# A change to a kernel

A Trainium2 kernel in raw Bass. Each change is traced through the code before it is run; then its result is given, and at the end why.

## The inputs

From the reference program:

~~~python
kernel_name = 'mk_dlrm_tower_d1_rec_r8_9c14e2'
~~~

The reference program's inputs, by name, type and shape:

~~~text
r_dense_t: float32 [2048, 256]
ids: int32 [2048, 26]
tbl_0: float32 [1250, 64]
tbl_1: float32 [1000, 64]
tbl_2: float32 [12500, 64]
tbl_3: float32 [1250, 64]
tbl_4: float32 [125000, 64]
tbl_5: float32 [125000, 64]
tbl_6: float32 [125000, 64]
tbl_7: float32 [1000, 64]
tbl_8: float32 [12500, 64]
tbl_9: float32 [1000, 64]
tbl_10: float32 [1250, 64]
tbl_11: float32 [1250, 64]
tbl_12: float32 [12500, 64]
tbl_13: float32 [12500, 64]
tbl_14: float32 [1250, 64]
tbl_15: float32 [12500, 64]
tbl_16: float32 [12500, 64]
tbl_17: float32 [1250, 64]
tbl_18: float32 [1250, 64]
tbl_19: float32 [1250, 64]
tbl_20: float32 [1250, 64]
tbl_21: float32 [1250, 64]
tbl_22: float32 [1250, 64]
tbl_23: float32 [1250, 64]
tbl_24: float32 [1000, 64]
tbl_25: float32 [12500, 64]
W_top1: float32 [768, 512]
b_top1: float32 [512]
W_top2: float32 [512, 256]
b_top2: float32 [256]
W_top3: float32 [256, 1]
L0_rec_Wd: float32 [128, 256]
L0_rec_gd: float32 [128]
L0_rec_bd: float32 [128]
L0_rec_Ws: float32 [128, 64]
L0_rec_gs: float32 [128]
L0_rec_bs: float32 [128]
L0_rec_Wsi: float32 [32, 26]
L0_rec_gsi: float32 [32]
L0_rec_bsi: float32 [32]
L0_rec_Wl: float32 [512, 528]
L0_rec_gl: float32 [512]
L0_rec_bl: float32 [512]
~~~

## The kernel

This version passes the check below. Parts that the changes do not touch are left out, as marked.

~~~python
from contextlib import ExitStack
import numpy as np
import concourse.bass as bass
from concourse import mybir
F32 = mybir.dt.float32
F32R = mybir.dt.float32r
I32 = mybir.dt.int32
ALU = mybir.AluOpType
ACT = mybir.ActivationFunctionType
AX_X = mybir.AxisListType.X
P = 128
B = 2048
N_SP, D = 26, 64
D_DENSE = 256
E = 128
PROJ = 32
MAXD, USED = 512, 384
H1, H2 = 512, 256
EPS = 1e-5
TILE = 128
TILES = B // TILE
BLK = TILE // 2
CHUNKS = BLK * N_SP // P
GROUPS = [range(c, min(c + 4, CHUNKS)) for c in range(0, CHUNKS, 4)]
BANK = 512
SPB = BANK // PROJ
MIX_BANKS = BLK // SPB
QUAD = 4
OTHERS = QUAD + 1
ZCOLS = OTHERS + QUAD * PROJ
QUADS = TILE // QUAD
QPK = PROJ // 4
STEPS = QPK + 1
Y_PART = [0, 1, 2, 0]
ZBANKS = 4
ZBATCH = [3, 3, 2]
ZDVE = [1, 1, 1]
ZDVE_TILE = sum(n > 0 for n in ZDVE)
COLS = [("gd", 1), ("bd", 1), ("gsi_p", 1), ("bsi_p", 1), ("gsi_q", STEPS), ("bsi_q", STEPS), ("gl", 3), ("bl", 3),
        ("b1", 4), ("b2", 2)]
def chunk_windows():
    out, at = [], 0
    for c in range(CHUNKS):
        first, last = c * P // N_SP, (c * P + P - 1) // N_SP
        while first <= last:
            bank = first // SPB
            end = min(last + 1, (bank + 1) * SPB)
            n = max(end - first, 3)
            start = min(first, (bank + 1) * SPB - n)
            out.append((c, start, n, bank, at))
            at += n
            first = end
    return out, at
WINDOWS, WIN_COLS = chunk_windows()
def tower(nc, io):
    with ExitStack() as ctx:
        def sb(name, shape, dt=F32):
            return ctx.enter_context(nc.sbuf_tensor(name, shape, dt))
        def sem(name):
            return ctx.enter_context(nc.semaphore(name))
        bank_a, bank_b, bank_c, bank_d = (
            ctx.enter_context(nc.psum_tensor(f"bank_{n}", [P, BANK], F32)) for n in "abcd")
        bank_z = ctx.enter_context(nc.psum_tensor("bank_z", [P, ZBANKS, BANK], F32))
        ident = sb("ident", [P, P])
        ones = sb("ones", [P, P])
        eps = sb("eps", [P, 1])
        ids_all = sb("ids_all", [P, TILES * 2 * CHUNKS], I32)
# ... lines 68 to 75 left out
        wsi_b = sb("wsi_b", [P, WIN_COLS, PROJ])
        wsi_n = sb("wsi_n", [N_SP, PROJ])
        bs_row = sb("bs_row", [N_SP, E])
        y_bias = sb("y_bias", [P, PROJ])
        wl = sb("wl", [P, STEPS, MAXD])
        fold_w = sb("fold_w", [P, STEPS, 65])
        mask_a = sb("mask_a", [P, 64])
        mask_b = sb("mask_b", [P, STEPS, 64])
        cols = sb("cols", [P, sum(n for _, n in COLS)])
        w1 = sb("w1", [P, 5, H1])
        w2 = sb("w2", [P, 4, H2])
        w3 = sb("w3", [P, 2])
# ... lines 88 to 94 left out
        dense_t = sb("dense_t", [P, 2, B])
# ... lines 96 to 98 left out
        rows = [sb(f"rows{i}", [P, CHUNKS, 2 * D]) for i in range(2)]
        rows_t = sb("rows_t", [P, CHUNKS, P])
        scaled = sb("scaled", [P, CHUNKS, 2 * D])
        row_var = sb("row_var", [P, 2 * CHUNKS])
        row_std = sb("row_std", [P, 2 * CHUNKS])
        row_r = sb("row_r", [P, 2 * CHUNKS])
        mixed = sb("mixed", [P, 2, 2, BANK], F32R)
        y = sb("y", [P, 3, 2, BANK])
        y_sq = sb("y_sq", [P, 2, 2, BANK])
        y_var = sb("y_var", [P, MIX_BANKS, 2 * SPB])
# ... lines 109 to 115 stand in the diff
        l_r = sb("l_r", [P, 1])
        z_row = sb("z_row", [P, USED])
        z_t = sb("z_t", [P, 3, TILE])
        h1 = sb("h1", [P, 4, TILE])
        h2 = sb("h2", [P, 2, TILE])
        x_row = sb("x_row", [P, 4, E])
        x_var = sb("x_var", [P, TILES])
        x_std = sb("x_std", [P, TILES])
        x_r = sb("x_r", [P, TILES])
        out_row = sb("out_row", [1, B])
# ... lines 126 to 134 left out
        turned = sem("turned")
        turned_kept = sem("turned_kept")
        gram_done = sem("gram_done")
        quad_done = sem("quad_done")
# ... lines 139 to 142 left out
        mix_done = sem("mix_done")
        mix_hi = sem("mix_hi")
        mix_lo = sem("mix_lo")
# ... lines 146 to 151 left out
        r_ready = sem("r_ready")
        x_placed = sem("x_placed")
        z_done = sem("z_done")
        z_kept_act = sem("z_kept_act")
        z_kept_dve = sem("z_kept_dve")
        sumx_placed = sem("sumx_placed")
        l_done = sem("l_done")
        l_var_done = sem("l_var_done")
        l_std_done = sem("l_std_done")
        l_r_done = sem("l_r_done")
        z_scaled = sem("z_scaled")
        z_turned = sem("z_turned")
        z_kept = sem("z_kept")
        h1_done, h1_kept, h2_done, h2_kept, out_done, out_kept = (
            sem(n) for n in ("h1_done", "h1_kept", "h2_done", "h2_kept", "out_done", "out_kept"))
# ... lines 167 to 172 stand in the diff
            n = per_bank * ZBANKS * QUAD
            out = []
# ... lines 175 to 204 stand in the diff
            def step(ins, name=None):
                count[0] += 1
                ins.then_inc(prep, 1)
                if name:
                    assert name not in prep_at
                    prep_at[name] = count[0]
                dve.wait_ge(prep, count[0])
            v = nc.vector
            step(v.memset(eps[:], EPS))
# ... lines 214 to 216 left out
            step(v.tensor_scalar(means[:, 0:1], means[:, 0:1], -1.0 / E, None, ALU.mult))
            step(v.tensor_scalar(ws_t[:], ws_t[:], means[:, 0:1], None, ALU.add), "ws_centred")
            step(v.memset(gram[:], 0.0))
            step(v.tensor_tensor(gs_row[:], ws_t[:], gs_row[:], ALU.mult))
# ... lines 221 to 223 left out
            step(v.tensor_copy(ws_e[:], bank_a[:, 0:P]), "ws_e")
            step(v.tensor_reduce(means[0:N_SP, 0:1], wsi_n[:], AX_X, ALU.add))
            step(v.tensor_scalar(means[0:N_SP, 0:1], means[0:N_SP, 0:1], -1.0 / PROJ, None, ALU.mult))
            step(v.tensor_scalar(wsi_n[:], wsi_n[:], means[0:N_SP, 0:1], None, ALU.add), "wsi_n")
            step(v.tensor_reduce(means[:, 0:2], wd_t[:], AX_X, ALU.add))
            step(v.tensor_scalar(means[:, 0:2], means[:, 0:2], -1.0 / E, None, ALU.mult))
# ... lines 230 to 233 left out
            for blk in range(2):
                half = slice(blk * D, (blk + 1) * D)
                step(v.tensor_scalar(gram[half, half], bank_b[half, half], 1.0 / E, None, ALU.mult),
                     "gram" if blk else None)
            dve.wait_ge(pe_prep, 3)
            step(v.tensor_copy(y_bias[:], bank_c[:, 0:PROJ]), "y_bias")
            for j in range(4):
                four = slice(4 * j, 4 * j + 4)
                dve.wait_ge(act_prep, j + 1)
                step(v.reciprocal(x_r[:, four], x_std[:, four]))
                if j:
                    dve.wait_ge(pe_prep, 3 + 4 + j)
                step(v.tensor_tensor(x_row[:], bank_z[:, j, :].rearrange("b (t e) -> b t e", t=4),
                                     x_r[:, four].rearrange("b (t o) -> b t o", o=1).broadcast_to([P, 4, E]),
                                     ALU.mult), f"x_row{j}")
                dve.wait_ge(pe_prep, 3 + 4 + j + 1)
                step(v.tensor_scalar(x_t[:, j * BANK:(j + 1) * BANK], bank_m[j % 2][:], col["gd"], col["bd"],
                                     ALU.mult, ALU.add), f"x{j}")
            dve.wait_ge(s_wsi, 16)
            m = means[:, 0:WIN_COLS]
            step(v.tensor_reduce(m, wsi_b[:], AX_X, ALU.add))
            step(v.tensor_scalar(m, m, -1.0 / PROJ, None, ALU.mult))
# ... lines 256 to 264 stand in the diff
                fw = fold_w[:, :, 0:64]
                step(v.tensor_tensor(fw, mask_a[:].rearrange("p (o n) -> p o n", o=1).broadcast_to([P, STEPS, 64]),
                                     bq.broadcast_to([P, STEPS, 64]), ALU.mult))
                step(v.scalar_tensor_tensor(out=fw, in0=mask_b[:], scalar=col["bsi_p"], in1=fw, op0=ALU.mult, op1=ALU.add))
                step(v.tensor_scalar(fold_w[:, :, 64:65], bq, col["bsi_p"], float(E), ALU.mult, ALU.mult), "fold_w")
                step(v.tensor_scalar(col["gsi_q"], col["gsi_q"], col["gsi_p"], None, ALU.mult))
                dve.wait_ge(pe_prep, 16)
                for t in range(STEPS):
                    step(v.tensor_scalar(wl[:, t, :], wl[:, t, :], col["gsi_q"][:, t:t + 1], None, ALU.mult))
                step(v.tensor_scalar(wl[3 * PROJ:P, QPK, :], bank_d[0:PROJ, :], col["gsi_p"][0:PROJ, :], None, ALU.mult))
                step(v.tensor_copy(wl[32:33, STEPS - 1, :], bank_d[32:33, :]))
                step(v.tensor_copy(wl[64:65, STEPS - 1, :], bank_d[64:65, :]))
                m = means[:, 0:STEPS]
                step(v.tensor_reduce(m, wl[:], AX_X, ALU.add))
                step(v.tensor_scalar(m, m, -1.0 / MAXD, None, ALU.mult))
                for t in range(STEPS):
                    step(v.tensor_scalar(wl[:, t, :], wl[:, t, :], m[:, t:t + 1], None, ALU.add))
                dve.wait_ge(pe_prep, 17)
                step(v.tensor_tensor(b1[:], bank_a[:, 0:4], col["b1"], ALU.add))
# ... lines 284 to 297 stand in the diff
                    if inter or j >= 2:
                        dve.wait_ge(y_done, 8 * t + 2 * j - 2)
                    for blk in range(2):
                        own, other = slice(D * blk, D * (blk + 1)), slice(D * (1 - blk), D * (2 - blk))
                        ins = v.tensor_tensor(mixed[other, j % 2, blk, :], bank_m[j % 2][own, :],
                                              mixed[own, j % 2, blk, :].bitcast(F32), ALU.subtract)
                    ins.then_inc(mix_lo, 1)
                def keep_y(j):
                    for blk in range(2):
                        dve.wait_ge(y_done, 8 * t + 2 * j + blk + 1)
                        if j == 3:
                            dve.wait_ge(y_squared, 4 * t + 1)
                            dve.wait_ge(r_ready, 4 * t + 1)
                        elif inter:
                            dve.wait_ge(y_squared, 4 * t)
                            dve.wait_ge(r_ready, 4 * t)
                        v.tensor_tensor(
                            y[:, Y_PART[j], blk, :].rearrange("e (s p) -> e s p", p=PROJ),
                            bank_g[blk][:].rearrange("e (s p) -> e s p", p=PROJ),
                            y_bias[:].rearrange("e (o p) -> e o p", o=1).broadcast_to([P, SPB, PROJ]),
                            ALU.add).then_inc(y_kept, 1)
                def y_mean_square(j):
                    dve.wait_ge(y_squared, 4 * t + j + 1)
                    if inter:
# ... lines 322 to 328 stand in the diff
                    v.reciprocal(y_r[:, j, :], y_std[:, j, :]).then_inc(y_r_done, 1)
                    dve.wait_ge(y_r_done, 4 * t + j + 1)
                    if inter:
                        dve.wait_ge(z_done, 3 * t)
                    for blk in range(2):
                        quad = blk * (QUADS // 2) + j * (SPB // QUAD)
                        ins = v.tensor_tensor(
                            r_vec[:, quad:quad + SPB // QUAD, OTHERS:ZCOLS].rearrange("e g (s p) -> e g s p", p=PROJ),
                            y[:, Y_PART[j], blk, :].rearrange("e (g s p) -> e g s p", g=SPB // QUAD, p=PROJ),
# ... lines 338 to 357 stand in the diff
                    v.reciprocal(row_r[:], row_std[:]).then_inc(rstd_done, 1)
                    dve.wait_ge(rstd_done, t + 1)
                    dve.wait_ge(var_done, t + 1)
                    for g in range(len(GROUPS)):
                        a, b = GROUPS[g][0], GROUPS[g][-1] + 1
                        v.tensor_tensor(scaled[:, a:b, :].rearrange("p c (a d) -> p (c a) d", d=D),
                                        rows[par][:, a:b, :].rearrange("p c (a d) -> p (c a) d", d=D),
# ... lines 365 to 400 stand in the diff
            for dst, src in ((ids_all, "ids"), (row_base, "row_base")):
                sp.dma_start(dst[:], io[src]).then_inc(s_ids, 16)
            for dst, src in ((ws_t, "ws_t"), (gs_row, "gs_row"), (ident, "ident"), (cols, "cols"),
                             (wd_t, "wd_t"), (wsi_n, "wsi_n"), (bs_row, "bs_row")):
                sp.dma_start(dst[:], io[src]).then_inc(s_small, 16)
            sp.dma_start(dense_t[:], io["dense_t"]).then_inc(s_dense, 16)
            sp.dma_start(wsi_b[:], io["wsi_b"]).then_inc(s_wsi, 16)
            for dst, src in ((wl, "wl"), (mask_a, "mask_a"), (mask_b, "mask_b")):
                sp.dma_start(dst[:], io[src]).then_inc(s_wl, 16)
            for dst, src in ((w1, "w1"), (w2, "w2"), (w3, "w3")):
                sp.dma_start(dst[:], io[src]).then_inc(s_top, 16)
            sp.wait_ge(out_kept, TILES)
            sp.dma_start(io["out"].rearrange("b o -> o b"), out_row[:]).then_inc(stored, 16)
            sp.wait_ge(stored, 16)
# ... lines 415 to 426 stand in the diff
                pool.wait_ge(ids_ready, t + 1)
                pool.sem_inc(ids_seen, 1)
                for n in range(2 * CHUNKS):
                    c, blk = divmod(n, 2)
                    nc.gpsimd.indirect_dma_start(
                        rows[par][:, c, D * blk:D * (blk + 1)], None, io["table"],
                        bass.IndirectOffsetOnAxis(ap=ids[par][:, n:n + 1], axis=0)).then_inc(gathered[par], 16)
            over_tiles(pool, gather)
        @block.tensor
        def _(pe):
            pe.wait_ge(s_small, 16 * 7)
            pe.wait_ge(prep, prep_at["ws_centred"])
            pe.transpose(bank_a[:, 0:P], ws_t[:], ident[:]).then_inc(pe_prep, 1)
# ... lines 440 to 442 left out
            pe.matmul(bank_c[:, 0:PROJ], bs_row[:], wsi_n[:], start=True, stop=True).then_inc(pe_prep, 1)
            pe.wait_ge(s_dense, 16)
            pe.wait_ge(prep, prep_at["wd_centred"])
            for j in range(4):
                for n in range(4):
                    first = (4 * j + n) * TILE
                    for i in range(2):
                        mm = pe.matmul(bank_z[:, j, n * E:(n + 1) * E], dense_t[:, i, first:first + TILE], wd_t[:, i, :],
                                       start=(i == 0), stop=(i == 1))
                mm.then_inc(pe_prep, 1)
            for j in range(4):
# ... lines 454 to 458 left out
                for n in range(4):
                    mm = pe.transpose(bank_m[j % 2][:, n * TILE:(n + 1) * TILE], x_row[:, n, :], ident[:])
                mm.then_inc(pe_prep, 1)
            for j in range(4):
                pe.wait_ge(prep, prep_at[f"x{j}"])
                pe.matmul(bank_z[:, j, :], ones[:], x_t[:, j * BANK:(j + 1) * BANK], start=True, stop=True)\
                    .then_inc(pe_prep, 1)
            pe.wait_ge(prep, prep_at["end"])
            pe.wait_ge(act_prep, 8)
            def prepare_rest():
                pe.wait_ge(prep, prep_at["fold_w"])
                pe.wait_ge(mix_lo, 4)
                for t in range(STEPS):
                    mm = pe.matmul(bank_d[0:65, :], fold_w[:, t, :], wl[:, t, :], start=(t == 0), stop=(t == STEPS - 1))
                mm.then_inc(pe_prep, 1)
                pe.wait_ge(s_top, 16 * 3)
                for k in range(4):
                    for c in range(3):
# ... lines 477 to 483 stand in the diff
                    mm.then_inc(turned, 1)
                def gram_product(g):
                    pe.wait_ge(turned_kept, 4 * t + g + 1)
                    if g == 0 and inter:
                        pe.wait_ge(y_kept, 8 * t)
                    if g >= 2:
                        pe.wait_ge(quad_done, 4 * t + g - 1)
                    for n, c in enumerate(GROUPS[g]):
# ... lines 492 to 510 stand in the diff
                    for n in range(per_bank * ZBANKS):
                        mm = pe.matmul(bank_z[:, n // per_bank, (n % per_bank) * ZCOLS:(n % per_bank + 1) * ZCOLS],
                                       r_vec[:, first + n, OTHERS:ZCOLS], r_vec[:, first + n, :], start=True, stop=True)
# ... lines 514 to 545 stand in the diff
                        o = (s0 - j * SPB) * PROJ
                        mm = pe.matmul(bank_m[j % 2][:, o:o + k * PROJ], scaled[:, c, :], wsi_b[:, w0:w0 + k, :],
                                       start=(n == 0), stop=(n == len(wins) - 1), skip_group_check=True)
                    mm.then_inc(mix_done, 1)
                def project(j):
                    pe.wait_ge(mix_lo, 4 * t + j + 1)
                    for blk in range(2):
                        if j == 0:
                            pe.wait_ge(quad_done, 4 * (t + 1))
                        else:
                            pe.wait_ge(y_kept, 8 * t + 2 * (j - 1) + blk + 1)
# ... lines 557 to 628 stand in the diff
        def _(act):
            act.wait_ge(prep, prep_at["constants"])
            for j in range(4):
                act.wait_ge(pe_prep, 4 + j)
                for n in range(4):
                    t = 4 * j + n
                    ins = nc.scalar.activation(y_sq[:, j // 2, j % 2, n * E:(n + 1) * E], bank_z[:, j, n * E:(n + 1) * E],
                                               ACT.Square, accum_out=x_var[:, t:t + 1])
                ins.then_inc(x_squared, 1)
                act.wait_ge(x_squared, j + 1)
                nc.scalar.activation(x_std[:, 4 * j:4 * j + 4], x_var[:, 4 * j:4 * j + 4], ACT.Sqrt, bias=eps[:],
                                     scale=1.0 / E).then_inc(act_prep, 1)
            for j in range(4):
                act.wait_ge(pe_prep, 12 + j)
# ... lines 643 to 662 stand in the diff
                    nc.scalar.activation(y_std[:, j, :], y_var[:, j, :], ACT.Sqrt, bias=eps[:], scale=1.0 / PROJ)\
                        .then_inc(y_std_done, 1)
                def keep_high(j):
                    act.wait_ge(mix_done, 4 * t + j + 1)
                    if inter or j >= 2:
                        act.wait_ge(y_done, 8 * t + 2 * j - 2)
                    for blk in range(2):
# ... lines 670 to 751 stand in the diff
def laid_out(x):
    f32 = np.float32
    tables = [np.asarray(x[f"tbl_{f}"]) for f in range(N_SP)]
    first_row = np.cumsum([0] + [t.shape[0] for t in tables])[:-1]
    feature = (np.arange(CHUNKS * P) % N_SP).reshape(CHUNKS, P)
    ids = np.asarray(x["ids"]).reshape(TILES, 2, CHUNKS, P).transpose(3, 0, 2, 1)
    wsi = np.asarray(x["L0_rec_Wsi"])
    wsi_b = np.zeros((P, WIN_COLS, PROJ), f32)
# ... lines 760 to 764 left out
    lin = np.asarray(x["L0_rec_Wl"])
    gsi, bsi = np.asarray(x["L0_rec_gsi"]), np.asarray(x["L0_rec_bsi"])
    wl = np.zeros((P, STEPS, MAXD), f32)
    gsi_q = np.ones((P, STEPS), f32)
    bsi_q = np.zeros((P, STEPS), f32)
    mask_a = np.zeros((P, 64), f32)
    mask_b = np.zeros((P, STEPS, 64), f32)
    for k in range(4):
        quarter = slice(PROJ * k, PROJ * (k + 1))
        mask_a[quarter, 0:PROJ] = np.eye(PROJ, dtype=f32)
        for t in range(QPK):
            q = QPK * k + t
# ... lines 777 to 779 left out
            for p in range(q + 1, PROJ):
                wl[PROJ * k + p, t] = lin[:, (p + 1) * p // 2 + q + 1]
    for p in range(PROJ):
        wl[p, QPK] = lin[:, (p + 1) * p // 2]
    mask_b[0:PROJ, QPK, PROJ] = 1.0
    cols = {
# ... lines 786 to 788 left out
        "gl": column(np.asarray(x["L0_rec_gl"])[:USED], 3), "bl": column(np.asarray(x["L0_rec_bl"])[:USED], 3),
# ... lines 790 to 792 left out
    top1 = np.concatenate([top1[:USED], top1[MAXD:]])
    dense_t = np.asarray(x["r_dense_t"]).T
    ws = np.asarray(x["L0_rec_Ws"])
    arrays = {
# ... lines 797 to 799 left out
        "ident": np.eye(P, dtype=f32),
# ... lines 801 to 803 left out
        "wsi_n": wsi.T, "wsi_b": wsi_b, "wl": wl, "mask_a": mask_a, "mask_b": mask_b,
        "wd_t": np.asarray(x["L0_rec_Wd"]).T.reshape(2, P, E).transpose(1, 0, 2),
        "dense_t": dense_t.reshape(2, P, B).transpose(1, 0, 2),
        "cols": np.concatenate([cols[name] for name, _ in COLS], axis=1),
        "w1": top1.reshape(5, P, H1).transpose(1, 0, 2),
        "w2": np.asarray(x["W_top2"]).reshape(4, P, H2).transpose(1, 0, 2),
        "w3": column(x["W_top3"], 2),
# ... lines 811 to 823 left out
~~~

## The check

Each version is built for the chip and then run in the instruction-level simulator with its race detector on. The run must end, and the outputs must be finite and agree with the reference within bounds. A version can fail by a data race, a semaphore race, a deadlock, NaN or inf, wrong values, a read of memory that it has not written, or a refusal by the build. The simulator fills memory that was never written with NaN and refuses most reads of bytes that still belong to an earlier tile.

## Change 1, to the kernel above

~~~diff
--- before.py
+++ after.py
@@ -109,7 +109,7 @@
         y_std = sb("y_std", [P, MIX_BANKS, 2 * SPB])
         y_r = sb("y_r", [P, MIX_BANKS, 2 * SPB])
         r_vec = sb("r_vec", [P, QUADS, ZCOLS])
-        zd = [sb(f"zd{i}", [P, STEPS, TILE]) for i in range(2)]
+        zd = sb("zd", [P, STEPS, TILE])
         l_sq = sb("l_sq", [P, MAXD])
         l_var = sb("l_var", [P, 1])
         l_std = sb("l_std", [P, 1])
@@ -167,6 +167,7 @@
         stored = sem("stored")
         bank_g = [bank_b, bank_c]
         bank_m = [bank_a, bank_d]
+        bank_l = bank_z[:, 0, :]
         def z_moves(batch):
             per_bank = ZBATCH[batch]
             first = sum(ZBATCH[:batch]) * ZBANKS * QUAD
@@ -175,30 +176,29 @@
             for j in range(QUAD):
                 src = bank_z[PROJ * j:PROJ * (j + 1), :, 0:per_bank * ZCOLS]
                 src = src.rearrange("p n (g c) -> p n g c", c=ZCOLS)
-                def to(par, k, t0, t1, j=j):
-                    v = zd[par][PROJ * k:PROJ * (k + 1), t0:t1, first:first + n]
+                def to(k, t0, t1, j=j):
+                    v = zd[PROJ * k:PROJ * (k + 1), t0:t1, first:first + n]
                     return v.rearrange("p t (n g j) -> p n g j t", n=ZBANKS, j=QUAD)[:, :, :, j, :]
                 for k in range(4):
                     c = OTHERS + PROJ * j + QPK * k
-                    out.append((lambda par, k=k, to=to: to(par, k, 0, QPK), src[:, :, :, c:c + QPK]))
-                out.append((lambda par, to=to: to(par, 0, QPK, STEPS), src[:, :, :, j:j + 1]))
-                out.append((lambda par, to=to: to(par, 3, QPK, STEPS), src[:, :, :, QUAD:QUAD + 1]))
+                    out.append((to(k, 0, QPK), src[:, :, :, c:c + QPK]))
+                out.append((to(0, QPK, STEPS), src[:, :, :, j:j + 1]))
+                out.append((to(3, QPK, STEPS), src[:, :, :, QUAD:QUAD + 1]))
             cut = 6 * (QUAD - ZDVE[batch])
             return out[:cut], out[cut:]
         prep_at = {}
         block = ctx.enter_context(nc.Block())
         def over_tiles(eng, body, between=lambda: None):
-            body(0, 0, True, False, False, False)
+            body(0, 0, True, False, False)
             between()
-            body(1, 1, True, True, False, False)
-            body(2, 0, True, True, True, False)
-            body(3, 1, True, True, True, True)
+            body(1, 1, True, True, False)
+            body(2, 0, True, True, True)
+            body(3, 1, True, True, True)
             with eng.Fori(2, TILES // 2) as i:
-                body(i * 2, 0, True, True, True, True)
-                body(i * 2 + 1, 1, True, True, True, True)
-            body(TILES, 0, False, True, True, True)
-            body(TILES + 1, 1, False, False, True, True)
-            body(TILES + 2, 0, False, False, False, True)
+                body(i * 2, 0, True, True, True)
+                body(i * 2 + 1, 1, True, True, True)
+            body(TILES, 0, False, True, True)
+            body(TILES + 1, 1, False, False, True)
         @block.vector
         def _(dve):
             count = [0]
@@ -256,9 +256,8 @@
             step(v.tensor_tensor(wsi_b[:], wsi_b[:],
                                  m.rearrange("p (w o) -> p w o", o=1).broadcast_to([P, WIN_COLS, PROJ]), ALU.add))
             step(v.memset(r_vec[:, :, QUAD:OTHERS], 1.0))
-            for i in range(2):
-                step(v.memset(zd[i][:, STEPS - 1, :], 0.0))
-                step(v.memset(zd[i][64:65, STEPS - 1, :], 1.0), "end" if i else None)
+            step(v.memset(zd[:, STEPS - 1, :], 0.0))
+            step(v.memset(zd[64:65, STEPS - 1, :], 1.0), "end")
             def prepare_rest():
                 dve.wait_ge(s_wl, 16 * 3)
                 bq = col["bsi_q"].rearrange("p (t o) -> p t o", o=1)
@@ -284,14 +283,15 @@
                 for c in range(3):
                     step(v.tensor_scalar(w1[:, c, :], w1[:, c, :], col["gl"][:, c:c + 1], None, ALU.mult),
                          "rest" if c == 2 else None)
-            def tile_work(t, par, load, inter, lin, top):
+            def tile_work(t, par, load, inter, top):
                 def keep_z(batch):
-                    moves = z_moves(batch)[1]
-                    if not moves:
+                    if not ZDVE[batch]:
                         return
                     dve.wait_ge(z_done, 3 * (t - 1) + batch + 1)
-                    for to, src in moves:
-                        ins = v.tensor_copy(to(1 - par), src)
+                    if batch == 0 and top:
+                        dve.wait_ge(l_done, t - 1)
+                    for to, src in z_moves(batch)[1]:
+                        ins = v.tensor_copy(to, src)
                     ins.then_inc(z_kept_dve, 1)
                 def keep_low(j):
                     dve.wait_ge(mix_hi, 4 * t + j + 1)
@@ -322,7 +322,7 @@
                         dve.wait_ge(y_std_done, 4 * (t - 1) + j + 1)
                     v.tensor_reduce(y_var[:, j, :], y_sq[:, j % 2, :, :].rearrange("e a (s p) -> e (a s) p", p=PROJ),
                                     AX_X, ALU.add).then_inc(y_var_done, 1)
-                def y_scale(j):
+                def y_scale(t, j, inter):
                     dve.wait_ge(y_std_done, 4 * t + j + 1)
                     if inter:
                         dve.wait_ge(r_ready, 4 * (t - 1) + j + 1)
@@ -338,20 +338,33 @@
                             y_r[:, j, blk * SPB:(blk + 1) * SPB].rearrange("e (g s o) -> e g s o", s=QUAD, o=1)
                             .broadcast_to([P, SPB // QUAD, QUAD, PROJ]), ALU.mult)
                     ins.then_inc(r_ready, 1)
-                if load:
-                    for g in range(len(GROUPS)):
-                        dve.wait_ge(gram_done, 4 * t + g + 1)
-                        if inter:
-                            dve.wait_ge(mix_done, 4 * t)
-                        a, b = GROUPS[g][0], GROUPS[g][-1] + 1
-                        v.tensor_tensor(scaled[:, a:b, :],
-                                        bank_g[g % 2][:, 0:(b - a) * P].rearrange("p (c n) -> p c n", n=P),
-                                        rows[par][:, a:b, :], ALU.mult).then_inc(quad_done, 1)
+                def square_form(g):
+                    dve.wait_ge(gram_done, 4 * t + g + 1)
+                    if inter:
+                        dve.wait_ge(mix_done, 4 * t)
+                    a, b = GROUPS[g][0], GROUPS[g][-1] + 1
+                    v.tensor_tensor(scaled[:, a:b, :],
+                                    bank_g[g % 2][:, 0:(b - a) * P].rearrange("p (c n) -> p c n", n=P),
+                                    rows[par][:, a:b, :], ALU.mult).then_inc(quad_done, 1)
+                if load:
+                    square_form(0)
+                    square_form(1)
+                if inter:
+                    y_scale(t - 1, 3, top)
+                if load:
+                    square_form(2)
+                    square_form(3)
+                if inter:
+                    keep_z(0)
+                if load:
                     dve.wait_ge(quad_done, 4 * (t + 1))
                     if inter:
                         dve.wait_ge(row_std_done, t)
                     v.tensor_reduce(row_var[:], scaled[:].rearrange("p c (a d) -> p (c a) d", d=D), AX_X, ALU.add)\
                         .then_inc(var_done, 1)
+                if inter:
+                    keep_z(1)
+                if load:
                     dve.wait_ge(row_std_done, t + 1)
                     if inter:
                         dve.wait_ge(rows_scaled, 4 * t)
@@ -365,36 +378,29 @@
                                         row_r[:, 2 * a:2 * b].rearrange("p (n o) -> p n o", o=1)
                                         .broadcast_to([P, 2 * (b - a), D]), ALU.mult).then_inc(rows_scaled, 1)
                 if inter:
-                    if lin:
-                        dve.wait_ge(l_done, t - 2)
-                    keep_z(0)
-                if lin:
-                    dve.wait_ge(l_std_done, t - 1)
-                    if top:
-                        dve.wait_ge(z_scaled, t - 2)
-                    v.reciprocal(l_r[:], l_std[:]).then_inc(l_r_done, 1)
-                if inter:
-                    keep_z(1)
+                    keep_z(2)
                 if load:
                     keep_low(0)
-                if inter:
-                    keep_z(2)
-                if load:
                     keep_low(1)
                     keep_y(0)
                     keep_low(2)
                     y_mean_square(0)
                     keep_y(1)
-                    y_scale(0)
+                    y_scale(t, 0, inter)
                     keep_low(3)
                     y_mean_square(1)
                     keep_y(2)
-                    y_scale(1)
+                    y_scale(t, 1, inter)
                     y_mean_square(2)
                     keep_y(3)
-                    y_scale(2)
+                if inter:
+                    dve.wait_ge(l_std_done, t)
+                    if top:
+                        dve.wait_ge(z_scaled, t - 1)
+                    v.reciprocal(l_r[:], l_std[:]).then_inc(l_r_done, 1)
+                if load:
+                    y_scale(t, 2, inter)
                     y_mean_square(3)
-                    y_scale(3)
             over_tiles(dve, tile_work, prepare_rest)
         @block.sync
         def _(sp):
@@ -415,12 +421,12 @@
         @block.gpsimd
         def _(pool):
             pool.wait_ge(s_ids, 32)
-            def gather(t, par, load, inter, lin, top):
+            def gather(t, par, load, inter, top):
                 if not load:
                     return
-                if lin:
+                if top:
                     pool.wait_ge(rows_scaled, len(GROUPS) * (t - 1))
-                if lin:
+                if top:
                     pool.wait_ge(gathered[par], (t - par) * (16 * CHUNKS))
                 nc.gpsimd.tensor_tensor(ids[par][:], ids_all[:, bass.ds(t * (2 * CHUNKS), 2 * CHUNKS)],
                                         row_base[:], ALU.add).then_inc(ids_ready, 1)
@@ -477,7 +483,7 @@
                         mm = pe.matmul(bank_a[:, k:k + 1], w1[:, c, k * P:(k + 1) * P], col["bl"][:, c:c + 1],
                                        start=(c == 0), stop=(c == 2))
                 mm.then_inc(pe_prep, 1)
-            def tile_work(t, par, load, inter, lin, top):
+            def tile_work(t, par, load, inter, top):
                 def turn(g):
                     for n, c in enumerate(GROUPS[g]):
                         mm = pe.transpose(bank_z[:, g, n * P:(n + 1) * P], rows[par][:, c, :], ident[:])
@@ -492,19 +498,21 @@
                         mm = pe.matmul(bank_g[g % 2][:, n * P:(n + 1) * P], rows_t[:, c, :], gram[:],
                                        start=True, stop=True)
                     mm.then_inc(gram_done, 1)
-                def z_banks_free(batch):
-                    pe.wait_ge(z_kept_act, 3 * (t - 1) + batch)
-                    if ZDVE[batch - 1]:
-                        pe.wait_ge(z_kept_dve, ZDVE_TILE * (t - 1) + sum(n > 0 for n in ZDVE[:batch]))
+                def z_banks_free(batches):
+                    pe.wait_ge(z_kept_act, 3 * (t - 1) + batches)
+                    if any(ZDVE[:batches]):
+                        pe.wait_ge(z_kept_dve, ZDVE_TILE * (t - 1) + sum(n > 0 for n in ZDVE[:batches]))
                 def interact(batch):
                     if batch == 0:
-                        pe.wait_ge(r_ready, 4 * t)
+                        pe.wait_ge(r_ready, 4 * (t - 1) + 3)
                         pe.wait_ge(x_placed, t)
                         if load:
                             pe.wait_ge(turned_kept, 4 * (t + 1))
-                        else:
-                            z_banks_free(0)
+                        elif top:
+                            pe.wait_ge(z_kept, t - 1)
                     else:
+                        if batch == 1:
+                            pe.wait_ge(r_ready, 4 * t)
                         z_banks_free(batch)
                     per_bank = ZBATCH[batch]
                     first = sum(ZBATCH[:batch]) * ZBANKS
@@ -514,32 +522,26 @@
                     mm.then_inc(z_done, 1)
                 def linear(steps):
                     if steps[0] == 0:
-                        pe.wait_ge(z_kept_act, 3 * (t - 1))
-                        if ZDVE_TILE:
-                            pe.wait_ge(z_kept_dve, ZDVE_TILE * (t - 1))
-                        pe.wait_ge(sumx_placed, t - 1)
+                        z_banks_free(3)
+                        pe.wait_ge(sumx_placed, t)
                         pe.wait_ge(prep, prep_at["rest"])
-                        if load:
-                            pe.wait_ge(mix_lo, 4 * t)
-                        elif top:
-                            pe.wait_ge(z_kept, t - 2)
                     for s in steps:
-                        mm = pe.matmul(bank_d[:], zd[par][:, s, :], wl[:, s, :], start=(s == 0), stop=(s == STEPS - 1))
+                        mm = pe.matmul(bank_l, zd[:, s, :], wl[:, s, :], start=(s == 0), stop=(s == STEPS - 1))
                     if steps[-1] == STEPS - 1:
                         mm.then_inc(l_done, 1)
+                def turn_z():
+                    pe.wait_ge(z_scaled, t)
+                    for c in range(3):
+                        mm = pe.transpose(bank_l[:, c * P:(c + 1) * P], z_row[:, c * P:(c + 1) * P], ident[:])
+                    mm.then_inc(z_turned, 1)
                 def mix(j):
                     if j == 0:
                         pe.wait_ge(rows_scaled, 4 * (t + 1))
-                        if inter:
-                            pe.wait_ge(mix_lo, 4 * t)
-                        if top:
-                            pe.wait_ge(out_kept, t - 2)
-                    elif j == 1:
-                        if lin:
-                            pe.wait_ge(z_kept, t - 1)
-                        elif inter:
-                            pe.wait_ge(mix_lo, 4 * t)
-                    else:
+                    if j < 2 and inter:
+                        pe.wait_ge(mix_lo, 4 * t)
+                    if j == 1 and top:
+                        pe.wait_ge(out_kept, t - 1)
+                    if j >= 2:
                         pe.wait_ge(mix_lo, 4 * t + j - 1)
                     wins = [w for w in WINDOWS if w[3] == j]
                     for n, (c, s0, k, _, w0) in enumerate(wins):
@@ -557,72 +559,77 @@
                         pe.matmul(bank_g[blk][:], proj_hi[:], mixed[:, j % 2, blk, :], start=True, stop=False)
                         pe.matmul(bank_g[blk][:], proj_lo[:], mixed[:, j % 2, blk, :], start=False, stop=True)\
                             .then_inc(y_done, 1)
-                def first_layer():
-                    pe.wait_ge(z_kept, t - 2)
-                    if load:
-                        pe.wait_ge(mix_lo, 4 * t)
-                    else:
-                        pe.wait_ge(out_kept, t - 3)
-                    dense = [dense_t[:, i, bass.ds((t - 3) * TILE, TILE)] for i in range(2)]
-                    for k in range(4):
+                def first_layer(part):
+                    if part == 0:
+                        pe.wait_ge(z_kept, t - 1)
+                        if load:
+                            pe.wait_ge(mix_lo, 4 * t)
+                        else:
+                            pe.wait_ge(out_kept, t - 2)
+                    dense = [dense_t[:, i, bass.ds((t - 2) * TILE, TILE)] for i in range(2)]
+                    for k in (2 * part, 2 * part + 1):
                         for c in range(5):
-                            mm = pe.matmul(bank_a[:, k * TILE:(k + 1) * TILE], w1[:, c, k * P:(k + 1) * P],
+                            mm = pe.matmul(bank_d[:, k * TILE:(k + 1) * TILE], w1[:, c, k * P:(k + 1) * P],
                                            z_t[:, c, :] if c < 3 else dense[c - 3], start=(c == 0), stop=(c == 4))
-                    mm.then_inc(h1_done, 1)
+                    if part == 1:
+                        mm.then_inc(h1_done, 1)
                 def second_layer():
-                    pe.wait_ge(h1_kept, t - 2)
+                    pe.wait_ge(h1_kept, t - 1)
                     for k in range(2):
                         for c in range(4):
-                            mm = pe.matmul(bank_a[:, k * TILE:(k + 1) * TILE], w2[:, c, k * P:(k + 1) * P], h1[:, c, :],
+                            mm = pe.matmul(bank_d[:, k * TILE:(k + 1) * TILE], w2[:, c, k * P:(k + 1) * P], h1[:, c, :],
                                            start=(c == 0), stop=(c == 3))
                     mm.then_inc(h2_done, 1)
                 def third_layer():
-                    pe.wait_ge(h2_kept, t - 2)
+                    pe.wait_ge(h2_kept, t - 1)
                     for c in range(2):
-                        mm = pe.matmul(bank_a[0:1, 0:TILE], w3[:, c:c + 1], h2[:, c, :], start=(c == 0), stop=(c == 1))
+                        mm = pe.matmul(bank_d[0:1, 0:TILE], w3[:, c:c + 1], h2[:, c, :], start=(c == 0), stop=(c == 1))
                     mm.then_inc(out_done, 1)
-                if top:
-                    first_layer()
                 if load:
                     pe.wait_ge(gathered[par], (t - par + 2) * (16 * CHUNKS))
-                    if lin:
-                        z_banks_free(0)
+                    if top:
+                        pe.wait_ge(z_kept, t - 1)
                     for g in range(len(GROUPS)):
                         turn(g)
-                if lin:
-                    linear(range(0, 4))
-                if load:
                     gram_product(0)
                     gram_product(1)
                 if top:
-                    second_layer()
+                    first_layer(0)
                 if load:
                     gram_product(2)
                     gram_product(3)
                 if inter:
                     interact(0)
-                if lin:
-                    linear(range(4, STEPS))
+                if top:
+                    first_layer(1)
+                if inter:
+                    interact(1)
+                if top:
+                    second_layer()
+                if inter:
+                    interact(2)
                 if top:
                     third_layer()
-                if inter:
-                    interact(1)
                 if load:
                     mix(0)
-                if lin:
-                    pe.wait_ge(z_scaled, t - 1)
-                    for c in range(3):
-                        mm = pe.transpose(bank_d[:, c * P:(c + 1) * P], z_row[:, c * P:(c + 1) * P], ident[:])
-                    mm.then_inc(z_turned, 1)
-                if inter:
-                    interact(2)
-                if load:
                     mix(1)
+                if inter:
+                    linear(range(0, 3))
+                if load:
                     project(0)
                     mix(2)
+                if inter:
+                    linear(range(3, 6))
+                if load:
                     project(1)
                     mix(3)
+                if inter:
+                    linear(range(6, STEPS))
+                if load:
                     project(2)
+                if inter:
+                    turn_z()
+                if load:
                     project(3)
             over_tiles(pe, tile_work, prepare_rest)
         @block.scalar
@@ -643,20 +650,20 @@
                 nc.scalar.copy(sum_x[PROJ:PROJ + 1, j * BANK:(j + 1) * BANK], bank_z[PROJ:PROJ + 1, j, :])\
                     .then_inc(act_prep, 1)
             act.wait_ge(prep, prep_at["end"])
-            def tile_work(t, par, load, inter, lin, top):
+            def tile_work(t, par, load, inter, top):
                 def keep_z(batch):
                     act.wait_ge(z_done, 3 * (t - 1) + batch + 1)
-                    if batch == 0 and lin:
-                        act.wait_ge(l_done, t - 2)
+                    if batch == 0 and top:
+                        act.wait_ge(l_done, t - 1)
                     for to, src in z_moves(batch)[0]:
-                        ins = nc.scalar.copy(to(1 - par), src)
+                        ins = nc.scalar.copy(to, src)
                     ins.then_inc(z_kept_act, 1)
                 def square(j):
                     act.wait_ge(y_kept, 8 * t + 2 * j + 2)
                     if inter or j >= 2:
                         act.wait_ge(y_var_done, 4 * t + j - 1)
                     nc.scalar.activation(y_sq[:, j % 2, :, :], y[:, Y_PART[j], :, :], ACT.Square).then_inc(y_squared, 1)
-                def y_root(j):
+                def y_root(t, j, inter):
                     act.wait_ge(y_var_done, 4 * t + j + 1)
                     if inter:
                         act.wait_ge(y_r_done, 4 * (t - 1) + j + 1)
@@ -670,82 +677,110 @@
                         own = slice(D * blk, D * (blk + 1))
                         ins = nc.scalar.copy(mixed[own, j % 2, blk, :], bank_m[j % 2][own, :])
                     ins.then_inc(mix_hi, 1)
-                if top:
-                    act.wait_ge(h1_done, t - 2)
-                    if not (isinstance(t, int) and t == 3):
-                        act.wait_ge(h2_done, t - 3)
+                def relu_1():
+                    act.wait_ge(h1_done, t - 1)
+                    if not (isinstance(t, int) and t == 2):
+                        act.wait_ge(h2_done, t - 2)
                     for k in range(4):
-                        ins = nc.scalar.activation(h1[:, k, :], bank_a[:, k * TILE:(k + 1) * TILE], ACT.Relu,
+                        ins = nc.scalar.activation(h1[:, k, :], bank_d[:, k * TILE:(k + 1) * TILE], ACT.Relu,
                                                    bias=b1[:, k:k + 1])
                     ins.then_inc(h1_kept, 1)
-                if load:
-                    for g in range(len(GROUPS)):
-                        act.wait_ge(turned, 4 * t + g + 1)
-                        if inter:
-                            act.wait_ge(gram_done, 4 * (t - 1) + g + 1)
-                        cs = GROUPS[g]
-                        nc.scalar.copy(rows_t[:, cs[0]:cs[-1] + 1, :],
-                                       bank_z[:, g, 0:len(cs) * P].rearrange("p (c n) -> p c n", n=P))\
-                            .then_inc(turned_kept, 1)
-                if top:
-                    act.wait_ge(h2_done, t - 2)
-                    if not (isinstance(t, int) and t == 3):
-                        act.wait_ge(out_done, t - 3)
+                def relu_2():
+                    act.wait_ge(h2_done, t - 1)
+                    if not (isinstance(t, int) and t == 2):
+                        act.wait_ge(out_done, t - 2)
                     for k in range(2):
-                        ins = nc.scalar.activation(h2[:, k, :], bank_a[:, k * TILE:(k + 1) * TILE], ACT.Relu,
+                        ins = nc.scalar.activation(h2[:, k, :], bank_d[:, k * TILE:(k + 1) * TILE], ACT.Relu,
                                                    bias=col["b2"][:, k:k + 1])
                     ins.then_inc(h2_kept, 1)
-                if load:
+                def keep_out():
+                    act.wait_ge(out_done, t - 1)
+                    nc.scalar.copy(out_row[:, bass.ds((t - 2) * TILE, TILE)], bank_d[0:1, 0:TILE]).then_inc(out_kept, 1)
+                def keep_turned(g):
+                    act.wait_ge(turned, 4 * t + g + 1)
+                    if inter:
+                        act.wait_ge(gram_done, 4 * (t - 1) + g + 1)
+                    cs = GROUPS[g]
+                    nc.scalar.copy(rows_t[:, cs[0]:cs[-1] + 1, :],
+                                   bank_z[:, g, 0:len(cs) * P].rearrange("p (c n) -> p c n", n=P))\
+                        .then_inc(turned_kept, 1)
+                def row_root():
                     act.wait_ge(var_done, t + 1)
                     if inter:
                         act.wait_ge(rstd_done, t)
                     nc.scalar.activation(row_std[:], row_var[:], ACT.Sqrt, bias=eps[:]).then_inc(row_std_done, 1)
-                if inter:
-                    keep_z(0)
-                    nc.scalar.copy(zd[1 - par][PROJ:PROJ + 1, STEPS - 1, :],
+                def place_sum_x():
+                    if top:
+                        act.wait_ge(l_done, t - 1)
+                    nc.scalar.copy(zd[PROJ:PROJ + 1, STEPS - 1, :],
                                    sum_x[PROJ:PROJ + 1, bass.ds((t - 1) * TILE, TILE)]).then_inc(sumx_placed, 1)
-                if lin:
-                    act.wait_ge(l_done, t - 1)
-                    nc.scalar.activation(l_sq[:], bank_d[:], ACT.Square, accum_out=l_var[:]).then_inc(l_var_done, 1)
-                    act.wait_ge(l_var_done, t - 1)
-                    act.wait_ge(l_r_done, t - 2)
-                    nc.scalar.activation(l_std[:], l_var[:], ACT.Sqrt, bias=eps[:], scale=1.0 / MAXD)\
-                        .then_inc(l_std_done, 1)
-                if top:
-                    act.wait_ge(out_done, t - 2)
-                    nc.scalar.copy(out_row[:, bass.ds((t - 3) * TILE, TILE)], bank_a[0:1, 0:TILE]).then_inc(out_kept, 1)
-                if inter:
-                    keep_z(1)
-                if lin:
-                    act.wait_ge(l_r_done, t - 1)
-                    if top:
-                        act.wait_ge(z_turned, t - 2)
-                    nc.scalar.activation(z_row[:], bank_d[:, 0:USED], ACT.Copy, scale=l_r[:]).then_inc(z_scaled, 1)
-                if load:
-                    keep_high(0)
-                if lin:
-                    act.wait_ge(z_turned, t - 1)
-                    if top:
-                        act.wait_ge(h1_done, t - 2)
-                    nc.scalar.copy(z_t[:], bank_d[:, 0:USED].rearrange("p (c b) -> p c b", c=3)).then_inc(z_kept, 1)
-                if inter:
-                    keep_z(2)
-                if load:
+                def place_x():
                     if inter:
                         act.wait_ge(z_done, 3 * t)
                     nc.scalar.copy(r_vec[:, :, 0:QUAD], x_t[:, bass.ds(t * TILE, TILE)].rearrange("p (g j) -> p g j", j=QUAD))\
                         .then_inc(x_placed, 1)
+                def linear_root():
+                    act.wait_ge(l_done, t)
+                    nc.scalar.activation(l_sq[:], bank_l, ACT.Square, accum_out=l_var[:]).then_inc(l_var_done, 1)
+                    act.wait_ge(l_var_done, t)
+                    if top:
+                        act.wait_ge(l_r_done, t - 1)
+                    nc.scalar.activation(l_std[:], l_var[:], ACT.Sqrt, bias=eps[:], scale=1.0 / MAXD)\
+                        .then_inc(l_std_done, 1)
+                def scale_z():
+                    act.wait_ge(l_r_done, t)
+                    if top:
+                        act.wait_ge(z_turned, t - 1)
+                    nc.scalar.activation(z_row[:], bank_l[:, 0:USED], ACT.Copy, scale=l_r[:]).then_inc(z_scaled, 1)
+                def keep_turned_z():
+                    act.wait_ge(z_turned, t)
+                    if top:
+                        act.wait_ge(h1_done, t - 1)
+                    nc.scalar.copy(z_t[:], bank_l[:, 0:USED].rearrange("p (c b) -> p c b", c=3)).then_inc(z_kept, 1)
+                if load:
+                    keep_turned(0)
+                if inter:
+                    y_root(t - 1, 3, top)
+                if load:
+                    keep_turned(1)
+                    keep_turned(2)
+                    keep_turned(3)
+                if inter:
+                    keep_z(0)
+                if load:
+                    row_root()
+                if top:
+                    relu_1()
+                if inter:
+                    keep_z(1)
+                if top:
+                    relu_2()
+                if inter:
+                    place_sum_x()
+                    keep_z(2)
+                if top:
+                    keep_out()
+                if load:
+                    place_x()
+                    keep_high(0)
                     keep_high(1)
                     square(0)
                     keep_high(2)
-                    y_root(0)
+                    y_root(t, 0, inter)
                     square(1)
                     keep_high(3)
-                    y_root(1)
+                    y_root(t, 1, inter)
                     square(2)
-                    y_root(2)
+                if inter:
+                    linear_root()
+                if load:
+                    y_root(t, 2, inter)
+                if inter:
+                    scale_z()
+                if load:
                     square(3)
-                    y_root(3)
+                if inter:
+                    keep_turned_z()
             over_tiles(act, tile_work)
 def column(a, n=1):
     return np.asarray(a).reshape(n, P).T
~~~

### Trace

1. Hunks in order.
 - `zd` goes from two buffers to one `[P, STEPS, TILE]`.
 - `bank_l = bank_z[:, 0, :]` is added. The linear product moves from bank_d to z bank 0, and `z_moves` loses `par`.
 - `over_tiles` drops one stage. Bodies are t=0 (load), 1 (+inter), 2 and up (+top), 16 (inter, top) and 17 (top).
 - Prep clears a single `zd`, and "end" moves onto its last memset.
 - DVE: `keep_z(0)` waits on `l_done`. `y_scale(t, j, inter)` takes its tile, and j=3 is deferred to the next body. `square_form`, `keep_z` and the `l_r` reciprocal are reordered.
 - Pool: `lin` becomes `top`.
 - PE: `interact` waits on r_ready in two stages. `linear` uses bank_l, `turn_z` is new, the top layers use bank_d, and the body is reordered.
 - ACT: the work is split into functions and reordered. Semaphores touched include l_done, l_std_done, l_r_done, z_scaled, z_turned, z_kept, h1/h2/out, sumx_placed, z_kept_act and z_kept_dve.

2. Stage counts. With inter true from t=1, l_done, l_std_done, l_r_done, z_scaled, z_turned and z_kept each reach t at the end of body t. With top true from t=2, h1_done, h2_done and out_kept reach t-1. Body 2 waits `z_kept, t - 1` = 1, body 16 waits 15, body 17 waits 16. The indices match the increments.

3. Does the single `zd` get overwritten early? `keep_z(0)` on both engines waits `l_done, t - 1`, and so does `place_sum_x`. In body 2 that is l_done ≥ 1, the end of body 1's linear. Later batches follow on the same queues after that wait. Linear reads only after `z_banks_free(3)` (act 3t, dve 3t) and `sumx_placed, t`. The rows at partitions 32 and 64 of step 8 are not targets of the moves, which write partitions 0–31 and 96–127 there. Closed.

4. May batch 0 of `interact` start at `r_ready, 4 * (t - 1) + 3`? SPB = 16, so part j fills quads 4j..4j+3 and 16+4j..19+4j. Part 3 fills 12–15 and 28–31. Batch 0 reads quads 0–11, batch 1 reads 12–23 and batch 2 reads 24–31. Batch 1 waits `r_ready, 4 * t`. The deferred `y_scale(t - 1, 3, top)` waits z_done 3(t-1), which ends tile t-2's interaction. Closed for both directions.

5. Bank z 0 as bank_l. In body 1, `linear` starts after z_kept_act 3 and z_kept_dve 3. Body 2's `turn(0)` writes the bank after `z_kept` ≥ 1, the last ACT read of it. Body 16 has no turn, but `interact(0)` takes `elif top: pe.wait_ge(z_kept, t - 1)`. That line closes it.

6. Bank d. `first_layer(0)` waits mix_lo 4t when loading. In body 16, `project(3)` of body 15 already held PE for mix_lo 64. `mix(1)` waits `out_kept, t - 1`, so the output copy has left the bank. Body 17 waits out_kept 15. In body 1, `mix(0)` waits rows_scaled 8, which DVE gives only after its `prepare_rest` reads of bank_d and bank_a. Closed.

7. Front half of body 1, by queue.
 - ACT copies turned group 0, then `y_root(0, 3, False)` needs y_var_done 4, which DVE gave at the end of body 0.
 - DVE does square forms 0 and 1, then `y_scale(0, 3, False)` on y_std_done 4.
 - PE runs grams 0–3 and `interact(0)`. Both engines keep batch 0, DVE gives var_done 2, ACT gives row_std_done 2, and DVE keeps batch 1.
 - PE reaches `mix(0)` once rows_scaled is 8, then `mix(1)`.
 Nothing circular appears here.

8. Back half of body 1, tail of each queue.
 - PE: `project(1)`, `mix(3)`, `linear(range(6, STEPS))`, `project(2)`, `turn_z()`, `project(3)`.
 - ACT: `square(2)`, `linear_root()`, `y_root(t, 2, inter)`, `scale_z()`, `square(3)`, `keep_turned_z()`.
 - DVE: `keep_y(2)`, `y_scale(t, 1, inter)`, `y_mean_square(2)`, `keep_y(3)`, then the wait on `l_std_done, t` and the reciprocal that increments `l_r_done`, then `y_scale(t, 2, inter)`.

9. Can `keep_y(3)` finish before the reciprocal that stands behind it? It waits `dve.wait_ge(y_done, 8 * t + 2 * j + blk + 1)`. For t=1, j=3, blk=0 that is 15. `project` gives `.then_inc(y_done, 1)` once per blk, so two per project. Body 0 leaves 8, and projects 0, 1 and 2 of body 1 bring it to 14. Only `project(3)` can give 15.

10. What holds `project(3)`? PE issues `turn_z()` before it, and that begins with `pe.wait_ge(z_scaled, t)`, here ≥ 1. z_scaled is 0 until `scale_z` of body 1, its first increment. `scale_z` begins with `act.wait_ge(l_r_done, t)`, also ≥ 1 from 0. The only increment of l_r_done is `v.reciprocal(l_r[:], l_std[:]).then_inc(l_r_done, 1)`, which on DVE follows `keep_y(3)`.

11. Could any engine pass its blocked wait? The waits sit in each engine's own instruction stream. The Trainium skill's PSUM page calls the ScalarE and VectorE queues strict FIFO, and its TensorE page says matmuls stay in program order, with only LDWEIGHTS pulled ahead. No other printed line increments z_scaled, l_r_done or y_done. The circle is DVE at y_done 15, PE at z_scaled 1, ACT at l_r_done 1, back to DVE. It needs no unlucky timing.

12. Does the run get as far as that circle? `linear_root` needs l_done 1, which PE gives before `project(2)`. `y_root(1, 2, True)` needs y_var_done 7 from `y_mean_square(2)`, which needs y_squared 7 from `square(2)`, and that needs y_kept 14 from `keep_y(2)`. All are given. ACT therefore reaches `scale_z` and stops there, with l_std_done already 1 but DVE never reading it.

13. Body 16 has load false, so DVE would have no `keep_y(3)` there, but the run never gets that far. Bodies 2 to 15 would repeat the same circle.

14. Weighing. Buffer and bank reuse close in steps 3 to 6, and no earlier race or unwritten read shows in bodies 0 and 1. The circle of steps 9 to 11 is certain on every schedule, in the first body with both load and inter. The forecast is a deadlock in body 1 among VectorE, TensorE and ScalarE.

Verdict before the run: it deadlocks (chance of passing: 2 in 100).

### Result

The version deadlocked.

~~~text
DeadlockException: Deadlock detected!
simulate(): machine quiescent with 12 timeline(s) still parked — deadlock:
  Core 0: PE waits for ACT, ACT waits for DVE, DVE waits for PE.
  The program has branches, so an instruction said to be still to come may never run.
  Core 0: PE is stuck at I-1971 (Matmult, kernel.py:535): z_scaled (Sem141) is 0 and must be >= 1. ACT I-3120 (Activation, kernel.py:734) would add 1, but ACT is stuck at it; 5 more instructions would add to it.
  Core 0: ACT is stuck at I-3120 (Activation, kernel.py:734): l_r_done (Sem140) is 0 and must be >= 1. DVE I-406 (Reciprocal, kernel.py:400) would add 1, but comes 4 instructions after I-399, where DVE is stuck; 5 more instructions would add to it.
  Core 0: DVE is stuck at I-399 (EventSemaphore, just before kernel.py:314): y_done (Sem125) is 14 and must be >= 15. PE I-1977 (Matmult, kernel.py:560) would add 1, but comes 5 instructions after I-1971, where PE is stuck; 33 more instructions would add to it.
  Core 0: SP is stuck at I-1128 (DMACopy, kernel.py:419): out_kept (Sem149) is 0 and must be >= 16. ACT I-3213 (TensorCopy, kernel.py:698) would add 1, but comes 78 instructions after I-3120, where ACT is st
~~~

## Trying a fix

Steps 9 to 11 of the trace found this circle: DVE stands at y_done 14 of 15 in `keep_y(3)`, PE at z_scaled 0 of 1 in `turn_z`, ACT at l_r_done 0 of 1 in `scale_z`. The reciprocal has to precede `keep_y(3)`; its own inputs need nothing from that call.

~~~diff
--- before.py
+++ after.py
@@ -393,5 +393,4 @@
                     y_scale(t, 1, inter)
                     y_mean_square(2)
-                    keep_y(3)
                 if inter:
                     dve.wait_ge(l_std_done, t)
@@ -400,4 +399,5 @@
                     v.reciprocal(l_r[:], l_std[:]).then_inc(l_r_done, 1)
                 if load:
+                    keep_y(3)
                     y_scale(t, 2, inter)
                     y_mean_square(3)
~~~

`y_mean_square(2)` shows that ACT has passed `square(2)`, and `linear_root` then needs only l_done, given before `project(2)`. The reciprocal therefore runs, `scale_z` and `turn_z` follow, and `project(3)` feeds `keep_y(3)`. `square(3)` comes after `scale_z`, so no new circle forms. Body 16 keeps its reciprocal, and no count or buffer size changes. The risk left is a race or wrong value in later bodies that the deadlock hid; reuse of zd, bank_z and bank_d appears guarded. Chance of passing: 91 in 100.

The patched version passed the check.

The run confirms the forecast: with the reciprocal ahead of `keep_y(3)`, every body ends and the values agree; the patched version was not run on a chip. It cures the fault, adds no wait and keeps the whole change. `keep_y(3)` now stands behind `l_std_done`, but `project(3)` already stood behind `turn_z()` and so behind that reciprocal. Moving `turn_z()` below `project(3)` on PE would also cut the circle; no run tested that.

## Why change 1 failed

The rule that decides the case comes from the code and the message: an engine stuck at a wait does not reach its later increments. The passing kernel gave the reciprocal between `keep_z(0)` and `keep_z(1)`, ahead of every `keep_y`, so it needed no `y_done` of its own body. A chip run (not run) would likely hang too: the Trainium skill's hang-debugging page lists an unsatisfiable set of semaphore waits as a usual cause.

The trace in hindsight. The forecast of a deadlock in body 1 was right, and steps 9 to 11 decided it. Step 12's claim that ACT gets as far as `scale_z` also holds, since ACT is stuck there. The failing run said nothing about body 2 and later, where steps 3, 5 and 6 placed much of the reuse of `zd` and the banks. The patched version keeps those lines, and its pass supports them in the simulator only.

To carry over. When work is moved on in-order engines that wait for one another, list each engine's waits and increments in issue order. Check that no increment stands behind a wait that can be satisfied only after that same increment, whether directly or through other engines.
